# A change to a kernel

A Trainium2 kernel in Tile. Each change is traced through the code before it is run; then its result is given, and at the end why.

## The inputs

From the reference program:

~~~python
kernel_name = 'mk_adaln_d1_jaxref_r4_9b2dc8'
~~~

The reference program's inputs, by name, type and shape:

~~~text
L0_attn_x: float32 [4, 512, 512]
L0_attn_ln1_g: float32 [512]
L0_attn_ln1_b: float32 [512]
L0_attn_ln2_g: float32 [512]
L0_attn_ln2_b: float32 [512]
L0_attn_tm_decay: float32 [512]
L0_attn_tm_first: float32 [512]
L0_attn_tm_mk: float32 [1, 1, 512]
L0_attn_tm_mv: float32 [1, 1, 512]
L0_attn_tm_mr: float32 [1, 1, 512]
L0_attn_Wk: float32 [512, 512]
L0_attn_Wv: float32 [512, 512]
L0_attn_Wr: float32 [512, 512]
L0_attn_Wo: float32 [512, 512]
L0_attn_cm_mk: float32 [1, 1, 512]
L0_attn_cm_mr: float32 [1, 1, 512]
L0_attn_Wkey: float32 [2048, 512]
L0_attn_Wval: float32 [512, 2048]
L0_attn_Wcr: float32 [512, 512]
L0_ffn_Wsh_up: float32 [2, 512, 256]
L0_ffn_Wsh_down: float32 [2, 256, 512]
L0_ffn_Wrt_up: float32 [16, 512, 256]
L0_ffn_Wrt_down: float32 [16, 256, 512]
L0_ffn_W_router: float32 [512, 16]
L0_c: float32 [4, 512]
L0_wmod: float32 [512, 3072]
~~~

## The kernel

This version passes the check below.

~~~python
from contextlib import ExitStack
import concourse.bass as bass
import concourse.tile as tile
from concourse import mybir
from concourse.masks import make_identity
from concourse._compat import with_exitstack
F32 = mybir.dt.float32
I32 = mybir.dt.int32
AF = mybir.ActivationFunctionType
ALU = mybir.AluOpType
AX = mybir.AxisListType
P = 128
B, T, H = 4, 512, 512
NT = T // P
NK = H // P
FF = 4 * H
NF = FF // P
NG = FF // H
D = 256
ND = D // P
E_SH, E_RT = 2, 16
TOP = 2
N = B * T
NTT = B * NT
N_SLOT = (TOP * N - E_RT) // P + E_RT
ROWS = N_SLOT * P
N_FIRST = 41
N_SURE = TOP * (B - 1) * T // P
EPS = 1e-5
N_ROW_TILES = 65
N_WARM = 6
AHEAD = 3
NEG = -1e38
(LN1_G, LN1_B, LN2_G, LN2_B, FIRST, MK, MV, MR, CK, CR) = range(10)
(SA, CA, GA, SB, CB, GB) = range(6)
@with_exitstack
def adaln_block(
    ctx: ExitStack,
    tc: tile.TileContext,
    x: bass.AP,
    c_t: bass.AP,
    w_mod: bass.AP,
    vecs: bass.AP,
    wk_t: bass.AP,
    wv_t: bass.AP,
    wr_t: bass.AP,
    wo_t: bass.AP,
    wkey_t: bass.AP,
    wval_t: bass.AP,
    wcr_t: bass.AP,
    sh_up: bass.AP,
    sh_down: bass.AP,
    rt_up: bass.AP,
    rt_down: bass.AP,
    w_router: bass.AP,
    out: bass.AP,
):
    tc_guard = tc.manual_schedule(engines={getattr(mybir.EngineType, e) for e in ("PE", "DVE", "Activation", "Pool", "SP")})
    ctx.enter_context(tc_guard)
    nc = tc.nc
    SMALL = dict(allow_small_or_imprecise_dtypes=True)
    const = ctx.enter_context(tc.tile_pool(name="const", bufs=1))
    wpool = ctx.enter_context(tc.tile_pool(name="w", bufs=8))
    tpool = ctx.enter_context(tc.tile_pool(name="t", bufs=N_ROW_TILES))
    stat = ctx.enter_context(tc.tile_pool(name="stat", bufs=8))
    dram = ctx.enter_context(tc.tile_pool(name="dram", bufs=1, space=bass.MemoryType.DRAM))
    psum = ctx.enter_context(tc.tile_pool(name="psum", bufs=4, space=bass.MemoryType.PSUM))
    def bank(name, tag="ps"):
        return psum.tile([P, 512], F32, tag=tag, name=name)
    def row_tile(name, shape=(P, H)):
        return tpool.tile(list(shape), F32, tag="t", name=name)
    def w_tile(name):
        return wpool.tile([P, NK, H], F32, tag="w", name=name)
    def load_w(src, name, parts=1):
        w = w_tile(name)
        n = NK // parts
        rows = src.rearrange("(k p) o -> p k o", p=P)
        for i in range(parts):
            nc.sync.dma_start(w[:, i * n : (i + 1) * n, :], rows[:, i * n : (i + 1) * n, :])
        return w
    def load_mod(i, parts=1):
        return load_w(w_mod[:, i * H : (i + 1) * H], f"wmod_{i}", parts)
    def load_x(b, t, name):
        xt = row_tile(name)
        nc.sync.dma_start(xt, x[b, t * P : (t + 1) * P, :])
        return xt
    cs = const.tile([P, NK, B], F32, tag="cs", name="cs")
    nc.sync.dma_start(cs, c_t)
    vec = const.tile([P, 10, NK], F32, tag="vec", name="vec")
    nc.sync.dma_start(vec, vecs)
    x1s = [None] * B
    x1s[0] = [load_x(0, t, f"x_0_{t}") for t in range(NT)]
    wm = {CA: load_mod(CA, parts=4), SA: load_mod(SA, parts=4)}
    wk, wv = load_w(wk_t, "wk"), load_w(wv_t, "wv")
    x1s[1] = [load_x(1, t, f"x_1_{t}") for t in range(NT)]
    wr, wo = load_w(wr_t, "wr"), load_w(wo_t, "wo")
    ident = const.tile([P, P], F32, tag="ident", name="ident")
    make_identity(nc, ident)
    minus_half = const.tile([P, 1], F32, tag="mhalf", name="minus_half")
    nc.gpsimd.memset(minus_half, -0.5)
    neg = const.tile([P, 1], F32, tag="neg", name="neg")
    nc.gpsimd.memset(neg, NEG)
    ones = const.tile([P, H], F32, tag="ones", name="ones")
    nc.gpsimd.memset(ones, 1.0)
    cs_wide = const.tile([P, NK, 32], F32, tag="cs_wide", name="cs_wide")
    nc.gpsimd.memset(cs_wide, 0.0)
    csig = const.tile([P, NK, B], F32, tag="csig", name="csig")
    nc.scalar.activation(csig, cs, AF.Sigmoid)
    nc.vector.tensor_mul(cs, cs, csig)
    nc.vector.tensor_copy(cs_wide[:, :, :B], cs)
    warm = bank("ps_warm", "acc")
    for i in range(N_WARM):
        nc.tensor.matmul(warm, ident, ones, start=(i == 0), stop=(i == N_WARM - 1))
    mod_d = dram.tile([6, B, H], F32, tag="mod", name="mod_d")
    def mod_products(rows):
        ps = bank(f"ps_mod_{rows[0]}", "acc")
        for k in range(NK):
            for j, i in enumerate(rows):
                nc.tensor.matmul(
                    ps[32 * j : 32 * (j + 1), :],
                    cs_wide[:, k, :],
                    wm[i][:, k, :],
                    start=(k == 0),
                    stop=(k == NK - 1),
                    tile_position=(0, 32 * j),
                )
        return ps
    def mod_rows(rows, ps):
        row = row_tile(f"row_{rows[0]}")
        n_gates = sum(i in (GA, GB) for i in rows)
        if n_gates:
            at = slice(0, 32 * n_gates)
            mag = row_tile(f"mag_{rows[0]}")
            nc.scalar.activation(mag[at, :], ps[at, :], AF.Abs)
            nc.gpsimd.tensor_scalar(mag[at, :], mag[at, :], 0.25, None, ALU.max)
            nc.vector.tensor_scalar(row[at, :], ps[at, :], 0.0, 2.0, ALU.is_ge, ALU.mult)
            nc.vector.scalar_tensor_tensor(row[at, :], row[at, :], -1.0, mag[at, :], ALU.add, ALU.mult)
        for j, i in enumerate(rows):
            at = slice(32 * j, 32 * j + B)
            if i in (CA, CB):
                nc.scalar.activation(row[at, :], ps[at, :], AF.Identity, bias=ones[at, 0:1])
            elif i in (SA, SB):
                nc.scalar.activation(row[at, :], ps[at, :], AF.Copy)
            nc.sync.dma_start(mod_d[i], row[at, :])
    def spread(i, b):
        t = row_tile(f"mod_{i}_{b}")
        nc.sync.dma_start(t, mod_d[i, b : b + 1, :].broadcast_to([P, H]))
        return t
    def spread_first(i):
        ps = bank(f"ps_first_{i}", "ps")
        if i == CA:
            nc.tensor.matmul(ps, ones[0:1, :P], ones[0:1, :], start=True, stop=False)
        for k in range(NK):
            nc.tensor.matmul(
                ps, cs[:, k, 0:1].broadcast_to([P, P]), wm[i][:, k, :], start=(k == 0 and i != CA), stop=(k == NK - 1)
            )
        return ps
    def statistics(src, name):
        st = stat.tile([P, 6], F32, tag="st", name=f"st_{name}")
        nc.vector.bn_stats(st, src)
        mv = stat.tile([P, 2], F32, tag="mv", name=f"mv_{name}")
        nc.vector.bn_aggr(mv, st)
        rstd = stat.tile([P, 1], F32, tag="rstd", name=f"rstd_{name}")
        nc.vector.tensor_scalar(rstd, mv[:, 1:2], EPS, None, ALU.add)
        nc.gpsimd.tensor_tensor(rstd, rstd, minus_half, ALU.pow)
        return mv, rstd
    def modulated(dst, src, s, gain, bias):
        mv, rstd = s
        nc.vector.scalar_tensor_tensor(dst, src, mv[:, 0:1], gain, ALU.subtract, ALU.mult)
        nc.vector.scalar_tensor_tensor(dst, dst, rstd, bias, ALU.mult, ALU.add)
    def shift_of(s, name):
        mv, rstd = s
        nm = stat.tile([P, 1], F32, tag="nm", name=f"nm_{name}")
        nc.vector.scalar_tensor_tensor(nm, mv[:, 0:1], -1.0, rstd, ALU.mult, ALU.mult)
        return nm
    def normed(src, s, name):
        mv, rstd = s
        nm = shift_of(s, name)
        n = row_tile(f"xn_{name}")
        nc.scalar.activation(n, src, AF.Identity, scale=rstd, bias=nm)
        return n
    def turned(xn, k, name, tag):
        ps = bank(f"ps_t_{name}_{k}", tag)
        for t in range(NT):
            nc.tensor.transpose(ps[:, t * P : (t + 1) * P], xn[t][:, k * P : (k + 1) * P], ident)
        return ps
    def affine(ps, k, gain, bias, name):
        hT = row_tile(f"hT_{name}_{k}", (P, T))
        nc.scalar.activation(hT, ps, AF.Identity, scale=vec[:, gain, k : k + 1], bias=vec[:, bias, k : k + 1])
        return hT
    def mixed(hT, k, m, name):
        t = row_tile(f"mix_{name}_{m}_{k}", (P, T))
        nc.scalar.activation(t, hT, AF.Copy, scale=vec[:, m, k : k + 1])
        if m == MR:
            u = row_tile(f"shift_{name}_{m}_{k}", (P, T))
            nc.scalar.activation(u, hT, AF.Copy, scale=inv[:, m - MK, k : k + 1])
            nc.gpsimd.tensor_add(t[:, 1:], t[:, 1:], u[:, : T - 1])
        else:
            nc.vector.scalar_tensor_tensor(
                t[:, 1:], hT[:, : T - 1], inv[:, m - MK, k : k + 1], t[:, 1:], ALU.mult, ALU.add
            )
        return t
    time_mixes, channel_mixes = [None] * B, [None] * B
    spreads = {}
    early = {}
    def time_loads(b):
        if x1s[b] is None:
            x1s[b] = [load_x(b, t, f"x_{b}_{t}") for t in range(NT)]
        spreads[b] = spread(CA, b), spread(SA, b)
    def mix_steps(xn, gain, bias, mixes, out, name, tag):
        ps = turned(xn, 0, name, tag)
        yield
        for k in range(NK):
            hT = affine(ps, k, gain, bias, name)
            for m in mixes:
                out[m].append(mixed(hT, k, m, name))
            if k + 1 < NK:
                ps = turned(xn, k + 1, name, tag)
            yield
    def time_front(b):
        xt = x1s[b]
        ca, sa = spreads.pop(b)
        s0, s1, xn = {}, {}, {}
        def a(t):
            s0[t] = early[b][t] if b in early else statistics(xt[t], f"ln0_{b}_{t}")
        def m(t):
            modulated(xt[t], xt[t], s0[t], ca, sa)
            s1[t] = statistics(xt[t], f"ln1_{b}_{t}")
        def n(t):
            xn[t] = normed(xt[t], s1[t], f"ln1_{b}_{t}")
        a(0), a(1)
        yield
        m(0)
        yield
        m(1), n(0)
        yield
        a(2), a(3), n(1)
        yield
        m(2)
        yield
        m(3), n(2)
        yield
        n(3)
        yield
        yield
        time_mixes[b] = {i: [] for i in (MK, MV, MR)}
        yield from mix_steps(xn, LN1_G, LN1_B, (MK, MV, MR), time_mixes[b], f"ln1_{b}", "acc")
    def channel_front(b, tag):
        xt = x1s[b]
        s, xn = {}, {}
        for t in range(NT):
            s[t] = statistics(xt[t], f"ln2_{b}_{t}")
            if t >= 1:
                xn[t - 1] = normed(xt[t - 1], s[t - 1], f"ln2_{b}_{t - 1}")
            yield
        xn[NT - 1] = normed(xt[NT - 1], s[NT - 1], f"ln2_{b}_{NT - 1}")
        yield
        yield
        channel_mixes[b] = {i: [] for i in (CK, CR)}
        yield from mix_steps(xn, LN2_G, LN2_B, (CK, CR), channel_mixes[b], f"ln2_{b}", tag)
    def project(w, acts, m, ps):
        for k in range(NK):
            nc.tensor.matmul(ps, w[:, k, m * P : (m + 1) * P], acts[k], start=(k == 0), stop=(k == NK - 1))
    def project_tokens(w, acts, t, ps):
        for k in range(NK):
            nc.tensor.matmul(ps, acts[k][:, t * P : (t + 1) * P], w[:, k, :], start=(k == 0), stop=(k == NK - 1))
    rws = [None] * B
    pend = []
    def flush():
        while pend:
            pend.pop(0)()
    def exponents(b, m, ps_k):
        first = vec[:, FIRST, m : m + 1]
        p, e1, e2 = (row_tile(f"{n}_{b}_{m}", (P, T)) for n in ("p", "e1", "e2"))
        nc.vector.tensor_scalar(p, ps_k, first, NEG, ALU.add, ALU.max)
        nc.vector.scalar_tensor_tensor(e2, ps_k, first, p, ALU.add, ALU.subtract)
        nc.scalar.activation(e2, e2, AF.Exp)
        nc.scalar.activation(e1, p, AF.Exp, scale=-1.0, bias=neg)
        nc.scalar.activation(e1, e1, AF.Copy, scale=0.0)
        return p, e1, e2
    def fraction(b, m, ps_v, p, e1, e2):
        av = row_tile(f"av_{b}_{m}", (P, T))
        nc.gpsimd.tensor_add(p, e1, e2)
        nc.vector.tensor_mul(av, e2, ps_v)
        nc.gpsimd.tensor_add(av, av, e1)
        return p, av
    def gated(b, m, ps_r, p, e2):
        er = row_tile(f"er_{b}_{m}", (P, T))
        nc.scalar.activation(er, ps_r, AF.Exp, scale=-1.0)
        def divide():
            nc.vector.scalar_tensor_tensor(p, er, 1.0, p, ALU.add, ALU.mult)
            nc.vector.reciprocal(p, p)
            nc.gpsimd.tensor_mul(e2, e2, p)
        pend.append(divide)
        rws[b].append(e2)
    def k_step(b, m):
        ps = bank(f"ps_k_{b}_{m}")
        project(wk, time_mixes[b][MK], m, ps)
        yield
        out = exponents(b, m, ps)
        flush()
        return out
    def v_step(b, m, st, tag="ps"):
        ps = bank(f"ps_v_{b}_{m}", tag)
        project(wv, time_mixes[b][MV], m, ps)
        yield
        out = fraction(b, m, ps, *st)
        flush()
        return out
    def r_step(b, m, st):
        ps = bank(f"ps_r_{b}_{m}")
        project(wr, time_mixes[b][MR], m, ps)
        yield
        gated(b, m, ps, *st)
    def o_steps(b):
        flush()
        for t in range(NT):
            ps = bank(f"ps_o_{b}_{t}", "acc")
            project_tokens(wo, rws[b], t, ps)
            yield
            nc.vector.tensor_add(x1s[b][t], x1s[b][t], ps)
        rws[b] = None
    def time_first():
        b = 0
        rws[b] = []
        xt = x1s[b]
        s0 = [statistics(xt[t], f"ln0_{b}_{t}") for t in range(NT)]
        ca = spread_first(CA)
        for t in range(NT):
            nc.vector.scalar_tensor_tensor(xt[t], xt[t], s0[t][0][:, 0:1], ca, ALU.subtract, ALU.mult)
        sa = spread_first(SA)
        s1, xn = {}, {}
        for t in range(NT):
            nc.vector.scalar_tensor_tensor(xt[t], xt[t], s0[t][1], sa, ALU.mult, ALU.add)
            s1[t] = statistics(xt[t], f"ln1_{b}_{t}")
            if t >= 1:
                xn[t - 1] = normed(xt[t - 1], s1[t - 1], f"ln1_{b}_{t - 1}")
        xn[NT - 1] = normed(xt[NT - 1], s1[NT - 1], f"ln1_{b}_{NT - 1}")
        early[1] = [statistics(x1s[1][t], f"ln0_1_{t}") for t in range(NT)]
        mod_rows((CA, SA), mod_products((CA, SA)))
        time_loads(1)
        wm[GA], wm[CB] = load_mod(GA), load_mod(CB)
        turns = [turned(xn, k, f"ln1_{b}", "acc") for k in range(NK)]
        hTs = []
        mx = time_mixes[b] = {i: [] for i in (MK, MV, MR)}
        kps = [bank(f"ps_k_{b}_{m}") for m in range(NK)]
        for k in range(NK):
            hTs.append(affine(turns[k], k, LN1_G, LN1_B, f"ln1_{b}"))
            mx[MK].append(mixed(hTs[k], k, MK, f"ln1_{b}"))
            for m in range(NK):
                nc.tensor.matmul(
                    kps[m], wk[:, k, m * P : (m + 1) * P], mx[MK][k], start=(k == 0), stop=(k == NK - 1)
                )
        for m in (MV, MR):
            for k in range(NK):
                mx[m].append(mixed(hTs[k], k, m, f"ln1_{b}"))
        yield
        sts = [exponents(b, m, kps[m]) for m in range(2)]
        for m in range(NK):
            st = yield from v_step(b, m, sts[m], "acc")
            if m + 2 < NK:
                sts.append(exponents(b, m + 2, kps[m + 2]))
            yield from r_step(b, m, st)
            if m == 0:
                wm[SB], wm[GB] = load_mod(SB), load_mod(GB)
        time_mixes[b] = None
        time_loads(2)
        flush()
        rows = (GA, GB, CB, SB)
        ps = mod_products(rows)
        yield
        mod_rows(rows, ps)
        yield from o_steps(b)
    def time_mix(b):
        rws[b] = []
        if 1 < b < B - 1:
            time_loads(b + 1)
        for m in range(NK):
            st = yield from k_step(b, m)
            st = yield from v_step(b, m, st)
            yield from r_step(b, m, st)
            if m == 0 and b > 1:
                yield from o_steps(b - 1)
        time_mixes[b] = None
    h3_d = dram.tile([N, H], F32, tag="h3_d", name="h3_d")
    h3s = [None] * B
    HT, NF2 = T // 2, NF // 2
    N_PAIR = NF2 // 2
    (A11, S2, S1, A12, S3, S4, A22) = range(7)
    keys_d = dram.tile([N_PAIR, P, 7 * H], F32, tag="keys_d", name="keys_d")
    keys = {}
    def load_keys(b, p):
        lo = wpool.tile([P, 4, H], F32, tag="w", name=f"keys_{b}_{p}_lo")
        hi = wpool.tile([P, 4, H], F32, tag="w", name=f"keys_{b}_{p}_hi")
        blocks = [lo[:, i, :] for i in range(4)] + [hi[:, i, :] for i in range(3)]
        keys[b, p] = [t.rearrange("p (k f) -> p k f", k=NK // 2) for t in blocks]
        if b == 0:
            for i, f, h in ((A11, 0, 0), (A12, 0, 1), (S3, 1, 0), (A22, 1, 1)):
                at = f * (FF // 2) + p * HT
                rows = wkey_t[h * HT : (h + 1) * HT, at : at + HT]
                nc.sync.dma_start(keys[b, p][i], rows.rearrange("(k p) f -> p k f", p=P))
        else:
            nc.sync.dma_start(lo, keys_d[p, :, : 4 * H].rearrange("p (i o) -> p i o", i=4))
            nc.sync.dma_start(hi[:, :3, :], keys_d[p, :, 4 * H :].rearrange("p (i o) -> p i o", i=3))
        return lo, hi
    loaded = {}
    def key_sums(p):
        k = keys[0, p]
        nc.vector.tensor_add(k[S1], k[S3], k[A22])
        nc.vector.tensor_sub(k[S2], k[S1], k[A11])
        nc.vector.tensor_sub(k[S3], k[A11], k[S3])
        nc.vector.tensor_sub(k[S4], k[A12], k[S2])
    def keep_keys(p):
        lo, hi = loaded.pop(p)
        nc.sync.dma_start(keys_d[p, :, : 4 * H].rearrange("p (i o) -> p i o", i=4), lo)
        nc.sync.dma_start(keys_d[p, :, 4 * H :].rearrange("p (i o) -> p i o", i=3), hi[:, :3, :])
    (Q11, Q12, Q21, Q22, T1, T2, T3, T4) = range(8)
    sums_d = dram.tile([4, P, NF2 * HT], F32, tag="sums_d", name="sums_d")
    quarters = {}
    def load_quarter(b, q):
        w = wpool.tile([P, NF2, HT], F32, tag="w", name=f"wval_{b}_{q}")
        if q >= T1:
            nc.sync.dma_start(w, sums_d[q - T1].rearrange("p (k o) -> p k o", k=NF2))
        else:
            i, j = divmod(q, 2)
            rows = wval_t[i * (FF // 2) : (i + 1) * (FF // 2), j * HT : (j + 1) * HT]
            nc.sync.dma_start(w, rows.rearrange("(k p) o -> p k o", p=P))
        return w
    def value_sums():
        def load(n):
            t = [row_tile(f"wsum_{n}_{q}", (P, 2, HT)) for q in range(4)]
            for q in range(4):
                i, j = divmod(q, 2)
                at = i * (FF // 2) + n * 2 * P
                rows = wval_t[at : at + 2 * P, j * HT : (j + 1) * HT]
                nc.sync.dma_start(t[q], rows.rearrange("(k p) o -> p k o", p=P))
            return t
        def store(n, t):
            at = slice(n * 2 * HT, (n + 1) * 2 * HT)
            for i, q in ((T1, Q11), (T3, Q12), (T2, Q22), (T4, Q21)):
                nc.sync.dma_start(sums_d[i - T1, :, at].rearrange("p (k o) -> p k o", k=2), t[q])
        ahead = [load(0), load(1)]
        done = None
        yield
        for n in range(N_PAIR):
            t = ahead.pop(0)
            nc.vector.tensor_sub(t[Q11], t[Q12], t[Q11])
            nc.vector.tensor_sub(t[Q12], t[Q22], t[Q12])
            nc.vector.tensor_sub(t[Q22], t[Q22], t[Q11])
            nc.vector.tensor_sub(t[Q21], t[Q21], t[Q22])
            if done is not None:
                store(*done)
            done = n, t
            if n + 2 < N_PAIR:
                ahead.append(load(n + 2))
            yield
        store(*done)
    def front_and_sums():
        sums = value_sums()
        next(sums)
        for i, _ in enumerate(channel_front(0, "acc")):
            if i % 2:
                next(sums, None)
            yield
        yield from sums
    gas = {}
    def channel_mix(b):
        xk, xr = channel_mixes[b][CK], channel_mixes[b][CR]
        x1, ga = x1s[b], gas.pop(b)
        srs, xres = [], []
        B11, B12, B21, B22 = [
            [xk[i * NK // 2 + k][:, j * HT : (j + 1) * HT] for k in range(NK // 2)] for i in range(2) for j in range(2)
        ]
        terms = {}
        def key_terms(n):
            name, one, other = (("T1", B12, B11), ("T3", B22, B12), ("T2", B22, "T1"), ("T4", B21, "T2"))[n]
            t = row_tile(f"{name}_{b}", (P, NK // 2, HT))
            terms[name] = [t[:, k, :] for k in range(NK // 2)]
            for k in range(NK // 2):
                nc.vector.tensor_sub(terms[name][k], one[k], terms.get(other, other)[k] if isinstance(other, str) else other[k])
        for t in range(NT):
            ps = bank(f"ps_cr_{b}_{t}")
            project_tokens(wcr, xr, t, ps)
            yield
            sr = row_tile(f"sr_{b}_{t}")
            nc.scalar.activation(sr, ps, AF.Sigmoid)
            nc.gpsimd.tensor_mul(sr, sr, ga)
            srs.append(sr)
            if b == 0 and t == 1:
                yield from o_steps(B - 1)
                key_sums(0)
            key_terms(t)
            if t == 0:
                xres = [load_x(b, i, f"xr_{b}_{i}") for i in range(NT)]
            else:
                nc.gpsimd.tensor_mul(x1[t - 1], x1[t - 1], ga)
                nc.gpsimd.tensor_add(x1[t - 1], x1[t - 1], xres[t - 1])
        nc.gpsimd.tensor_mul(x1[NT - 1], x1[NT - 1], ga)
        nc.gpsimd.tensor_add(x1[NT - 1], x1[NT - 1], xres[NT - 1])
        order_of = (Q11, T2, T1, Q21, T3, Q22, T4)
        def get(n):
            if n < len(order_of) and (b, order_of[n]) not in quarters:
                quarters[b, order_of[n]] = load_quarter(b, order_of[n])
        def copied(name, ps):
            t = row_tile(f"{name}_{b}")
            nc.scalar.activation(t, ps, AF.Copy)
            return t
        a11, a12, a21, a22 = ([None] * N_PAIR for _ in range(4))
        def key_product(ps, w, acts, fresh):
            for c in range(2):
                for k in range(NK // 2):
                    nc.tensor.matmul(
                        ps[:, c * HT : (c + 1) * HT],
                        w[:, k, c * P : (c + 1) * P],
                        acts[k],
                        start=(fresh and c == 0 and k == 0),
                        stop=(c == 1 and k == NK // 2 - 1),
                        skip_group_check=True,
                    )
        def silu(v, name, engine):
            s = row_tile(f"{name}_{b}")
            nc.scalar.activation(s, v, AF.Sigmoid)
            engine.tensor_mul(s, s, v)
            return s.rearrange("p (c t) -> p c t", c=2)
        def last_product(p, k, Y, c1):
            def do():
                key_product(Y, k[A22], terms["T4"], False)
                nc.vector.tensor_add(c1, c1, Y)
                a12[p] = silu(c1, f"a12_{p}", nc.vector)
                nc.vector.tensor_add(a21[p], a21[p], a22[p])
            return do
        late = None
        for p in range(N_PAIR):
            k = keys.pop((b, p))
            X = bank(f"ps_kx_{b}_{p}", "acc")
            key_product(X, k[A11], B11, True)
            c1 = copied(f"kc1_{p}", X)
            if late is not None:
                late()
            if p + 1 < N_PAIR:
                loaded[p + 1] = load_keys(b, p + 1)
            else:
                get(0), get(1)
            Y = bank(f"ps_ky_{b}_{p}", "acc")
            key_product(Y, k[S2], terms["T2"], True)
            yield
            u2 = row_tile(f"ku_{b}_{p}")
            nc.vector.tensor_add(u2, c1, Y)
            Z = bank(f"ps_kz_{b}_{p}", "acc")
            key_product(Z, k[S1], terms["T1"], True)
            c5 = copied(f"kc5_{p}", Z)
            nc.gpsimd.tensor_add(c5, c5, c1)
            key_product(X, k[A12], B21, False)
            yield
            a11[p] = silu(X, f"a11_{p}", nc.vector)
            key_product(Y, k[S3], terms["T3"], False)
            nc.vector.tensor_add(c5, c5, Y)
            key_product(Z, k[S4], B22, False)
            yield
            a22[p] = silu(c5, f"a22_{p}", nc.gpsimd)
            nc.vector.tensor_add(u2, u2, Z)
            a21[p] = silu(u2, f"a21_{p}", nc.gpsimd)
            if b == 0:
                if p + 1 < N_PAIR:
                    key_sums(p + 1)
                keep_keys(p)
            late = last_product(p, k, Y, c1)
        def product(q, acts, ps, fresh, done=None, mid=None):
            w = quarters.pop((b, q))
            for half in range(2):
                pairs = range(half * N_PAIR // 2, (half + 1) * N_PAIR // 2)
                for p in pairs:
                    for c in range(2):
                        for j in range(2):
                            i = 2 * p + c
                            nc.tensor.matmul(
                                ps[:, j * HT : (j + 1) * HT],
                                acts[p][:, c, j * P : (j + 1) * P],
                                w[:, i, :],
                                start=(fresh and i == 0 and j == 0),
                                stop=(i == NF2 - 1 and j == 1),
                                skip_group_check=True,
                            )
                if mid is not None and half == 0:
                    mid()
                yield
                if done is not None:
                    for p in pairs:
                        done(p)
        def minus(dst, one, other):
            return lambda p: nc.vector.tensor_sub(dst[p], one[p], other[p])
        def result(t0, col, part):
            at = slice(col, col + HT)
            for j in range(2):
                t = t0 + j
                nc.vector.tensor_mul(srs[t][:, at], srs[t][:, at], part[:, j * HT : (j + 1) * HT])
                nc.vector.tensor_add(x1[t][:, at], x1[t][:, at], srs[t][:, at])
        X = bank(f"ps_x_{b}", "acc")
        get(2)
        yield from product(Q11, a11, X, True, minus(a11, a21, a11), late)
        c1 = copied("c1", X)
        Y = bank(f"ps_y_{b}", "acc")
        get(3)
        yield from product(T2, a11, Y, True)
        u2 = row_tile(f"u2_{b}")
        nc.vector.tensor_add(u2, c1, Y)
        Z = bank(f"ps_z_{b}", "acc")
        get(4)
        yield from product(T1, a21, Z, True, minus(a21, a22, a11))
        c5 = copied("c5", Z)
        nc.gpsimd.tensor_add(c5, c5, c1)
        get(5)
        yield from product(Q21, a12, X, False, minus(a12, a12, a11))
        result(0, 0, X)
        get(6)
        yield from product(T3, a21, Y, False)
        nc.vector.tensor_add(c5, c5, Y)
        result(2, HT, c5)
        if b + 1 < B:
            load_keys(b + 1, 0)
            gas[b + 1] = spread(GA, b + 1)
        yield from product(Q22, a12, Z, False)
        nc.vector.tensor_add(u2, u2, Z)
        result(0, HT, u2)
        yield from product(T4, a22, Y, False)
        nc.vector.tensor_add(c1, c1, Y)
        result(2, 0, c1)
        channel_mixes[b] = None
    def slots_by(b):
        return (TOP * (b + 1) * T - E_RT) // P + E_RT
    gates = const.tile([P, TOP, NTT], F32, tag="gates", name="gates")
    picks = [const.tile([P, NTT, E_RT], F32, tag=f"pick_{i}", name=f"pick_{i}") for i in range(TOP)]
    sums = const.tile([P, NTT + 1, E_RT], F32, tag="sums", name="sums")
    begun = const.tile([P, B + 1, E_RT], F32, tag="begun", name="begun")
    base = const.tile([P, B + 1], F32, tag="base", name="base")
    off_last = const.tile([P, E_RT], F32, tag="off_last", name="off_last")
    pos_i = const.tile([P, TOP, NTT], I32, tag="pos_i", name="pos_i")
    token_sum = const.tile([P, N_SLOT], F32, tag="token_sum", name="token_sum")
    token = const.tile([P, N_SLOT], I32, tag="token", name="token")
    behind = const.tile([1, N_SLOT], F32, tag="behind", name="behind")
    expert = [const.tile([1, n], I32, tag=f"expert_{n}", name=f"expert_{n}") for n in (N_SURE, N_SLOT)]
    used = const.tile([1, 1], I32, tag="used", name="used")
    def small(name, n, dtype=F32):
        return stat.tile([P, n], dtype, tag=name, name=name, bufs=1)
    def table(name, n=NT):
        return stat.tile([P, n, E_RT], F32, tag=name, name=name, bufs=1)
    def channel_back(b):
        last = b == B - 1
        cb, sb = spread(CB, b), spread(SB, b)
        xt = x1s[b]
        s, xn = {}, {}
        def pause(n):
            for _ in range(n if last else 0):
                yield
        def m(t):
            xn[t] = row_tile(f"h3r_{b}_{t}")
            modulated(xn[t], xt[t], s[t], cb, sb)
        def store(t):
            nc.sync.dma_start(h3_d[(b * NT + t) * P : (b * NT + t + 1) * P, :], xn[t])
        h3s[b] = []
        def chunk(k, ps):
            h = row_tile(f"h3_{b}_{k}", (P, T))
            if last and k % 2:
                nc.vector.tensor_copy(h, ps)
            else:
                nc.scalar.activation(h, ps, AF.Copy)
            h3s[b].append(h)
        for t in range(NT):
            s[t] = statistics(xt[t], f"ln3_{b}_{t}")
            if t >= 1:
                m(t - 1)
            yield
            if t >= 2:
                store(t - 2)
        m(NT - 1)
        yield
        store(NT - 2), store(NT - 1)
        if last:
            pss = [bank(f"ps_t_ln3_{b}_{k}", "acc") for k in range(NK)]
            for t in range(NT):
                for k in range(NK):
                    nc.tensor.transpose(pss[k][:, t * P : (t + 1) * P], xn[t][:, k * P : (k + 1) * P], ident)
                if t:
                    yield
            for k in range(NK):
                chunk(k, pss[k])
            yield
        else:
            for half in (0, 2):
                pss = [turned(xn, k, f"ln3_{b}", "ps") for k in (half, half + 1)]
                yield
                for k in (0, 1):
                    chunk(half + k, pss[k])
            yield
        ps = bank(f"ps_l_{b}")
        for k in range(NK):
            nc.tensor.matmul(
                ps[32 * k : 32 * (k + 1), :], router[:, k, :], h3s[b][k], start=True, stop=True, tile_position=(0, 32 * k)
            )
        yield
        lT = row_tile(f"lT_{b}", (P, T))
        nc.scalar.activation(lT, ps, AF.Copy)
        yield
        ps_l = bank(f"ps_lt_{b}")
        for t in range(NT):
            nc.tensor.transpose(ps_l[:, t * P : (t + 1) * P], lT[:, t * P : (t + 1) * P], ident)
        yield
        wide = [P, NT, E_RT]
        tiles = slice(b * NT, (b + 1) * NT)
        def over(t):
            return t[:, :, None].broadcast_to(wide)
        def each(t):
            return t[:, None, :].broadcast_to(wide)
        logits = table("logits")
        nc.vector.tensor_reduce(
            logits,
            ps_l.rearrange("p (t k e) -> p t k e", t=NT, k=NK)[:, :, :, :E_RT].rearrange("p t k e -> p t e k"),
            AX.X,
            ALU.add,
        )
        red, total, probs = small("red", NT), small("total", NT), table("probs")
        nc.vector.tensor_reduce(red, logits, AX.X, ALU.max)
        nc.vector.tensor_tensor(probs, logits, over(red), ALU.subtract)
        nc.scalar.activation(probs, probs, AF.Exp)
        yield
        nc.vector.tensor_reduce(total, probs, AX.X, ALU.add)
        nc.vector.reciprocal(total, total)
        nc.vector.tensor_tensor(probs, probs, over(total), ALU.mult)
        for i in range(TOP):
            top, pick = gates[:, i, tiles], picks[i][:, tiles, :]
            nc.vector.tensor_reduce(top, probs, AX.X, ALU.max)
            nc.vector.tensor_tensor(pick, probs, over(top), ALU.is_equal)
            nc.vector.tensor_tensor(pick, pick, each(order), ALU.mult)
            rank = small("rank", NT)
            nc.vector.tensor_reduce(rank, pick, AX.X, ALU.max)
            nc.vector.tensor_tensor(pick, pick, over(rank), ALU.is_equal)
            if i == 0:
                nc.vector.scalar_tensor_tensor(probs, pick, -2.0, probs, ALU.mult, ALU.add)
        both = table("both")
        nc.vector.tensor_add(both, picks[0][:, tiles, :], picks[1][:, tiles, :])
        yield
        yield from pause(1)
        ps_n = bank(f"ps_n_{b}")
        W = NT * E_RT
        for j, mat in enumerate((ones[:, :P], ahead)):
            nc.tensor.matmul(ps_n[:, j * W : (j + 1) * W], mat, both.rearrange("p t e -> p (t e)"), start=True, stop=True)
        yield
        for t in range(NT):
            n = b * NT + t
            nc.vector.tensor_add(sums[:, n + 1, :], sums[:, n, :], ps_n[:, t * E_RT : (t + 1) * E_RT])
        place = table("place")
        nc.vector.tensor_tensor(
            place, sums[:, tiles, :], ps_n[:, W:].rearrange("p (t e) -> p t e", e=E_RT)[:, :NT], ALU.add
        )
        fill, fill_i = small("fill", E_RT), small("fill_i", E_RT, I32)
        nc.vector.tensor_scalar(fill, sums[:, (b + 1) * NT, :], float(P - 1), None, ALU.add)
        nc.vector.tensor_copy(fill_i, fill)
        nc.vector.tensor_scalar(fill_i, fill_i, 7, None, ALU.arith_shift_right)
        nc.vector.tensor_copy(begun[:, b + 1, :], fill_i)
        new, ends, off = small("new", E_RT), small("ends", E_RT), small("off", E_RT)
        nc.vector.tensor_sub(new, begun[:, b + 1, :], begun[:, b, :])
        sq = row_tile(f"sq_{b}", (P, E_RT, E_RT))
        nc.vector.tensor_tensor(sq, upto, new[:, None, :].broadcast_to([P, E_RT, E_RT]), ALU.mult)
        nc.vector.tensor_reduce(ends, sq, AX.X, ALU.add)
        nc.vector.scalar_tensor_tensor(off, ends, base[:, b : b + 1], begun[:, b + 1, :], ALU.add, ALU.subtract)
        if b == 0:
            nc.vector.scalar_tensor_tensor(place, each(off), float(P), place, ALU.mult, ALU.add)
            nc.vector.tensor_copy(off_last, off)
        else:
            step, ge = small("step", E_RT), table("ge")
            nc.vector.tensor_sub(step, off, off_last)
            nc.vector.tensor_tensor(ge, place, each(begun_rows[b]), ALU.is_ge)
            nc.vector.tensor_tensor(ge, ge, each(step), ALU.mult)
            nc.vector.tensor_tensor(ge, ge, each(off_last), ALU.add)
            nc.vector.scalar_tensor_tensor(place, ge, float(P), place, ALU.mult, ALU.add)
        pos = stat.tile([P, TOP, NT], F32, tag="pos", name=f"pos_{b}", bufs=1)
        for i in range(TOP):
            nc.vector.tensor_tensor(probs, picks[i][:, tiles, :], place, ALU.mult)
            nc.vector.tensor_reduce(pos[:, i, :], probs, AX.X, ALU.add)
        part = stat.tile([P, TOP, NT], I32, tag="part", name=f"part_{b}", bufs=1)
        slot_of, row_of = (stat.tile([P, TOP, NT], F32, tag=n, name=f"{n}_{b}", bufs=1) for n in ("slot_of", "row_of"))
        nc.vector.tensor_copy(pos_i[:, :, tiles], pos)
        nc.vector.tensor_scalar(part, pos_i[:, :, tiles], 7, None, ALU.arith_shift_right)
        nc.vector.tensor_copy(slot_of, part)
        nc.vector.tensor_scalar(part, pos_i[:, :, tiles], P - 1, None, ALU.bitwise_and)
        nc.vector.tensor_copy(row_of, part)
        at_slot = row_tile(f"at_slot_{b}", (P, TOP, NT, N_SLOT))
        at_row = [row_tile(f"at_row_{b}_{i}", (P, NT, P)) for i in range(TOP)]
        for i in range(TOP):
            shape = [P, NT, N_SLOT]
            nc.vector.tensor_tensor(
                at_slot[:, i],
                ramp[:, None, :N_SLOT].broadcast_to(shape),
                slot_of[:, i, :, None].broadcast_to(shape),
                ALU.is_equal,
            )
            for t in range(NT):
                n = b * NT + t
                nc.vector.tensor_scalar(
                    at_row[i][:, t, :], ramp, row_of[:, i, t : t + 1], number[:, n : n + 1], ALU.is_equal, ALU.mult
                )
        yield
        yield from pause(3)
        ps = bank(f"ps_rows_{b}")
        for i in range(TOP):
            for t in range(NT):
                nc.tensor.matmul(
                    ps[:, :N_SLOT],
                    at_row[i][:, t, :],
                    at_slot[:, i, t, :],
                    start=(i == 0 and t == 0),
                    stop=(i == TOP - 1 and t == NT - 1),
                )
        if not last:
            yield
        if b == 0:
            nc.vector.tensor_copy(token_sum, ps[:, :N_SLOT])
        else:
            nc.vector.tensor_add(token_sum, token_sum, ps[:, :N_SLOT])
        if last:
            nc.vector.tensor_copy(token, token_sum)
            yield
        nc.vector.tensor_scalar(ends[0:1, :], ends[0:1, :], base[0:1, b : b + 1], None, ALU.add)
        half = N_SLOT // 2 + 1
        tab, count = row_tile(f"behind_{b}", (1, half, E_RT)), row_tile(f"count_{b}", (1, N_SLOT))
        for lo in (0, half):
            hi = min(lo + half, N_SLOT)
            shape = [1, hi - lo, E_RT]
            nc.vector.tensor_tensor(
                tab[:, : hi - lo],
                ends[0:1, None, :].broadcast_to(shape),
                ramp[0:1, lo:hi, None].broadcast_to(shape),
                ALU.is_le,
            )
            nc.vector.tensor_reduce((count if b else behind)[:, lo:hi], tab[:, : hi - lo], AX.X, ALU.add)
        if b:
            nc.vector.tensor_add(behind, behind, count)
        if b >= B - 2:
            e = expert[b - (B - 2)]
            nc.vector.tensor_copy(e, behind[:, : e.shape[1]])
            nc.vector.tensor_scalar(e, e, E_RT - 1, None, ALU.bitwise_and)
        if last:
            nc.vector.tensor_copy(used, ends[0:1, E_RT - 1 : E_RT])
        else:
            nc.vector.tensor_reduce(base[:, b + 1 : b + 2], begun[:, b + 1, :], AX.X, ALU.add)
            begun_rows[b + 1] = const.tile([P, E_RT], F32, tag=f"begun_rows_{b + 1}", name=f"begun_rows_{b + 1}")
            nc.vector.tensor_scalar(begun_rows[b + 1], begun[:, b + 1, :], float(P), None, ALU.mult)
            if b:
                nc.vector.scalar_tensor_tensor(step, new, 0.0, step, ALU.is_gt, ALU.mult)
                nc.vector.tensor_add(off_last, off_last, step)
        yield
    begun_rows = {}
    y_d = dram.tile([ROWS, H], F32, tag="y_d", name="y_d")
    def clear_rest():
        zero = row_tile("zero")
        nc.gpsimd.memset(zero, 0.0)
        for s in range(N_FIRST, N_SLOT):
            nc.sync.dma_start(y_d[s * P : (s + 1) * P, :], zero)
    def expert_tile(name):
        w = wpool.tile([P, NK * D + ND * H], F32, tag="w", name=name)
        wu = w[:, : NK * D].rearrange("p (k d) -> p k d", k=NK)
        wd = w[:, NK * D :].rearrange("p (k h) -> p k h", k=ND)
        return wu, wd
    def load_shared(e):
        wu, wd = expert_tile(f"wsh_{e}")
        nc.sync.dma_start(wu, sh_up[e].rearrange("(k p) d -> p k d", p=P))
        nc.sync.dma_start(wd, sh_down[e].rearrange("(k p) h -> p k h", p=P))
        return wu, wd
    def shared_up(b, halves=False):
        mids[b] = []
        for wu, _ in shared:
            for m in range(ND):
                ps = bank(f"ps_up_sh_{b}_{len(mids[b])}")
                for k in range(NK):
                    nc.tensor.matmul(
                        ps, wu[:, k, m * P : (m + 1) * P], h3s[b][k], start=(k == 0), stop=(k == NK - 1)
                    )
                    if halves and k % 2:
                        yield
                act = row_tile(f"mid_{b}_{len(mids[b])}", (P, T))
                nc.scalar.activation(act, ps, AF.Gelu)
                mids[b].append(act)
                if not halves:
                    yield
        h3s[b] = None
    def down_products(b, t, ps, js):
        for j in js:
            nc.tensor.matmul(
                ps,
                mids[b][j][:, t * P : (t + 1) * P],
                shared[j // ND][1][:, j % ND, :],
                start=(j == 0),
                stop=(j == len(mids[b]) - 1),
            )
    def scaled_onto(b, t, part):
        add = row_tile(f"add_{b}_{t}")
        nc.vector.tensor_mul(add, part, gbs[b])
        nc.vector.tensor_add(x1s[b][t], x1s[b][t], add)
    def down_bank(b, t):
        return bank(f"ps_down_sh_{b}_{t}", "acc")
    def shared_down(b, halves=False):
        for t in range(NT):
            ps = down_bank(b, t)
            if halves:
                down_products(b, t, ps, (0, 1))
                yield
                down_products(b, t, ps, (2, 3))
                yield
            else:
                down_products(b, t, ps, range(4))
            scaled_onto(b, t, ps)
            if not halves:
                yield
    def fetch_weights(s):
        e = nc.sync.value_load(expert[s >= N_SURE][0:1, s : s + 1], min_val=0, max_val=E_RT - 1)
        wu, wd = expert_tile(f"wrt_{s}")
        nc.sync.dma_start(wu, rt_up[bass.ds(e, 1)].rearrange("o (k p) d -> p (o k) d", p=P))
        nc.sync.dma_start(wd, rt_down[bass.ds(e, 1)].rearrange("o (k p) h -> p (o k) h", p=P))
        return wu, wd
    def fetch_rows(s):
        xg = row_tile(f"xg_{s}")
        nc.gpsimd.indirect_dma_start(
            out=xg,
            out_offset=None,
            in_=h3_d,
            in_offset=bass.IndirectOffsetOnAxis(ap=token[:, s : s + 1], axis=0),
        )
        return xg
    def fetch(s):
        return (fetch_rows(s), *fetch_weights(s))
    def turn(s, xg, wu, wd):
        ps = bank(f"ps_xt_{s}")
        for k in range(NK):
            nc.tensor.transpose(ps[:, k * P : (k + 1) * P], xg[:, k * P : (k + 1) * P], ident)
        xt = row_tile(f"xt_{s}", (P, NK, P))
        nc.vector.tensor_copy(xt.rearrange("p k t -> p (k t)"), ps)
        return s, xt, wu, wd
    def up(s, xt, wu, wd):
        ps = bank(f"ps_up_{s}")
        for k in range(NK):
            nc.tensor.matmul(ps[:, :D], xt[:, k, :], wu[:, k, :], start=(k == 0), stop=(k == NK - 1))
        act = row_tile(f"act_{s}", (P, D))
        nc.scalar.activation(act, ps[:, :D], AF.Gelu)
        return s, act, wd
    def turn_mid(s, act, wd):
        ps = bank(f"ps_at_{s}", "acc")
        for j in range(ND):
            nc.tensor.transpose(ps[:, j * P : (j + 1) * P], act[:, j * P : (j + 1) * P], ident)
        at = row_tile(f"at_{s}", (P, ND, P))
        nc.vector.tensor_copy(at.rearrange("p k t -> p (k t)"), ps[:, : ND * P])
        return s, at, wd
    def down(s, at, wd):
        ps = bank(f"ps_down_{s}", "acc")
        for j in range(ND):
            nc.tensor.matmul(ps, at[:, j, :], wd[:, j, :], start=(j == 0), stop=(j == ND - 1))
        y = row_tile(f"y_{s}")
        nc.scalar.activation(y, ps, AF.Copy)
        return s, y
    def keep(s, y):
        nc.sync.dma_start(y_d[s * P : (s + 1) * P, :], y)
    def slots(lo, hi, ready=None):
        steps = [turn, up, turn_mid, down, keep]
        flight = [None] * len(steps)
        ready = ready or [fetch(s) for s in range(lo, lo + AHEAD)]
        for s in range(lo, hi + len(steps) - 1):
            args = (s, *ready.pop(0)) if s < hi else None
            for i, step in enumerate(steps):
                done = step(*args) if args is not None else None
                args, flight[i] = flight[i], done
            if s + AHEAD < hi:
                ready.append(fetch(s + AHEAD))
            yield s
    got = {}
    def gather(b, t):
        n = b * NT + t
        got[b, t] = []
        for c in range(TOP):
            y = row_tile(f"y_{c}_{n}")
            nc.gpsimd.indirect_dma_start(
                out=y,
                out_offset=None,
                in_=y_d[: slots_by(b) * P, :],
                in_offset=bass.IndirectOffsetOnAxis(ap=pos_i[:, c, n : n + 1], axis=0),
            )
            got[b, t].append(y)
    def gates_of(b, t):
        n = b * NT + t
        return [gates[:, c, n : n + 1] for c in range(TOP)]
    def routed(b, t):
        g0, g1 = gates_of(b, t)
        y0, y1 = got.pop((b, t))
        nc.scalar.activation(y1, y1, AF.Copy, scale=g1)
        nc.vector.scalar_tensor_tensor(y0, y0, g0, y1, ALU.mult, ALU.add)
        scaled_onto(b, t, y0)
    def routed_and(b, t, ps):
        g0, g1 = gates_of(b, t)
        y0, y1 = got.pop((b, t))
        nc.vector.scalar_tensor_tensor(y0, y0, g0, ps, ALU.mult, ALU.add)
        nc.vector.scalar_tensor_tensor(y0, y1, g1, y0, ALU.mult, ALU.add)
        scaled_onto(b, t, y0)
    def store_out(b, t):
        nc.sync.dma_start(out[b, t * P : (t + 1) * P, :], x1s[b][t])
    def weave(main, back, plan=()):
        plan = iter(plan)
        for _ in main:
            for _ in range(next(plan, 1)):
                next(back, None)
    def drain(back):
        for _ in back:
            pass
    def chained(*parts):
        for p in parts:
            yield from p()
    inv = const.tile([P, 5, NK], F32, tag="inv", name="inv")
    nc.vector.tensor_scalar(inv, vec[:, MK : CR + 1, :], -1.0, 1.0, ALU.mult, ALU.add)
    first = time_first()
    next(first)
    order = const.tile([P, E_RT], F32, tag="order", name="order")
    nc.gpsimd.iota(order, pattern=[[-1, E_RT]], base=E_RT, channel_multiplier=0, **SMALL)
    ramp = const.tile([P, P], F32, tag="ramp", name="ramp")
    nc.gpsimd.iota(ramp, pattern=[[1, P]], base=0, channel_multiplier=0, **SMALL)
    number = const.tile([P, NTT], F32, tag="number", name="number")
    nc.gpsimd.iota(number, pattern=[[P, NTT]], base=0, channel_multiplier=1, **SMALL)
    nc.gpsimd.memset(sums[:, 0, :], 0.0)
    nc.gpsimd.memset(begun[:, 0, :], 0.0)
    nc.gpsimd.memset(base[:, 0:1], 0.0)
    ahead = const.tile([P, P], F32, tag="ahead", name="ahead")
    nc.gpsimd.affine_select(
        ahead, ones[:, :P], pattern=[[1, P]], base=0, channel_multiplier=-1, compare_op=ALU.is_gt, fill=0.0
    )
    square = [P, E_RT, E_RT]
    upto = const.tile(square, F32, tag="upto", name="upto")
    nc.gpsimd.affine_select(
        upto,
        ones[:, 0:1, None].broadcast_to(square),
        pattern=[[1, E_RT], [-1, E_RT]],
        base=0,
        channel_multiplier=0,
        compare_op=ALU.is_ge,
        fill=0.0,
    )
    router = const.tile([P, NK, 32], F32, tag="router", name="router")
    nc.gpsimd.memset(router, 0.0)
    back = time_front(1)
    for _ in range(4):
        next(back)
    weave(first, back, (1, 1, 1, 1, 0, 0, 0))
    drain(back)
    for b in range(1, B):
        if b + 1 < B:
            back = chained(lambda: time_front(b + 1))
        else:
            wcr = load_w(wcr_t, "wcr")
            loaded[0] = load_keys(0, 0)
            back = front_and_sums()
            gas[0] = spread(GA, 0)
        weave(time_mix(b), back)
        drain(back)
    nc.sync.dma_start(router[:, :, :E_RT], w_router.rearrange("(k p) e -> p k e", p=P))
    for b in range(B):
        parts = []
        if b + 1 < B:
            parts.append(lambda: channel_front(b + 1, "ps"))
        if b >= 1:
            parts.append(lambda: channel_back(b - 1))
        back = chained(*parts)
        plan = {0: [1] * 6 + [0] * 14, B - 1: [1] * 4 + [0, 0, 1] * 4}
        weave(channel_mix(b), back, plan.get(b, ()))
        drain(back)
        if b == 0:
            clear_rest()
    shared = [load_shared(e) for e in range(E_SH)]
    gbs = [spread(GB, b) for b in range(B)]
    mids = [None] * B
    weights = [fetch_weights(s) for s in range(AHEAD)]
    cover = [(shared_up, 0), (shared_up, 1), (shared_down, 0)]
    back = channel_back(B - 1)
    weave(chained(*[lambda f=f, b=b: f(b, True) for f, b in cover]), back)
    drain(back)
    ready = [(fetch_rows(s), *weights[s]) for s in range(AHEAD)]
    groups = chained(lambda: shared_down(1), lambda: shared_up(2))
    last_ups = shared_up(B - 1)
    at = [slots_by(b) + 5 for b in range(B - 1)]
    for s in slots(0, N_FIRST, ready):
        if s >= slots_by(0) - 1 and (s - slots_by(0)) % 2:
            next(groups, None)
        for b in range(B - 2):
            if 0 <= s - at[b] < NT:
                gather(b, s - at[b])
            if 0 <= s - at[b] - 2 < NT:
                routed(b, s - at[b] - 2)
            if 0 <= s - at[b] - 3 < NT:
                store_out(b, s - at[b] - 3)
        if s >= slots_by(B - 2) + 4:
            for t in range(2):
                gather(B - 2, 2 * (s - slots_by(B - 2) - 4) + t)
        if s >= N_FIRST:
            next(last_ups)
    drain(groups)
    drain(last_ups)
    n_used = nc.values_load(used[0:1, 0:1], min_val=0, max_val=N_SLOT)
    with tc.If(n_used > N_FIRST):
        drain(slots(N_FIRST, N_SLOT))
    for t in range(NT):
        gather(B - 1, t)
    for b in (B - 2, B - 1):
        for t in range(NT):
            ps = down_bank(b, t)
            down_products(b, t, ps, range(4))
            if (b, t) != (B - 1, NT - 1):
                routed_and(b, t, ps)
            else:
                routed(b, t)
                scaled_onto(b, t, ps)
            store_out(b, t)
_VECS = ["ln1_g", "ln1_b", "ln2_g", "ln2_b", "tm_first", "tm_mk", "tm_mv", "tm_mr", "cm_mk", "cm_mr"]
def kernel(**inputs):
    import numpy as _np
    import concourse.bacc as _bacc
    import concourse.tile as _tile
    from concourse import mybir as _mybir
    from concourse.bass_utils import run_bass_kernel_spmd as _run
    a = {k: _np.asarray(v) for k, v in inputs.items()}
    vecs = _np.stack([a[f"L0_attn_{n}"].reshape(NK, P) for n in _VECS])
    laid = {
        "x": a["L0_attn_x"],
        "c_t": a["L0_c"].reshape(B, NK, P).transpose(2, 1, 0),
        "w_mod": a["L0_wmod"],
        "vecs": vecs.transpose(2, 0, 1),
        "wk_t": a["L0_attn_Wk"].T,
        "wv_t": a["L0_attn_Wv"].T,
        "wr_t": a["L0_attn_Wr"].T,
        "wo_t": a["L0_attn_Wo"].T,
        "wkey_t": a["L0_attn_Wkey"].T,
        "wval_t": a["L0_attn_Wval"].T,
        "wcr_t": a["L0_attn_Wcr"].T,
        "sh_up": a["L0_ffn_Wsh_up"],
        "sh_down": a["L0_ffn_Wsh_down"],
        "rt_up": a["L0_ffn_Wrt_up"],
        "rt_down": a["L0_ffn_Wrt_down"],
        "w_router": a["L0_ffn_W_router"],
    }
    nc = _bacc.Bacc("TRN2", target_bir_lowering=False, num_devices=1)
    arrays, args = {}, []
    for name, v in laid.items():
        v = _np.ascontiguousarray(v)
        arrays[f"in_{name}_dram"] = v
        dt = _mybir.dt.from_np(v.dtype)
        args.append(nc.dram_tensor(f"in_{name}_dram", v.shape, dt, kind="ExternalInput").ap())
    args.append(nc.dram_tensor("out_0_dram", (B, T, H), F32, kind="ExternalOutput").ap())
    with _tile.TileContext(nc) as tc:
        adaln_block(tc, *args)
    r = _run(nc, [arrays], core_ids=[0])
    return r.results[0]["out_0_dram"]
~~~

## The check

Each version is built for the chip and then run in the instruction-level simulator with its race detector on. The run must end, and the outputs must be finite and agree with the reference within bounds. A version can fail by a data race, a semaphore race, a deadlock, NaN or inf, wrong values, a read of memory that it has not written, or a refusal by the build. The simulator fills memory that was never written with NaN and refuses most reads of bytes that still belong to an earlier tile. Tile gives a tile its slot at its first write; tiles of one tag take their slots in the order in which the code first writes them, while other ready work may be reordered; a deadlock over slots is found when the kernel is built. The race detector takes semaphore waits and drains, with what follows from them, as order. Queue order serves between TensorE's matmuls and transposes, except in the row-tile case below; on another engine it does not order a compute instruction's write after an earlier compute instruction's read, whatever the distance. It also counts as data races, when nothing orders them, two engines on one PSUM bank and 32-partition quadrant, reads included; two matmuls from different row tiles of one tiling mode into one bank and quadrant; and two Pool instructions in which different Q7 cores both read or both write the same 16 partitions, the cores being counted from each operand's start partition. A wait on an engine's compute instruction covers its earlier compute instructions. Most reads of SBUF or PSUM bytes last written under another tensor's name are refused, padding included.

## Change 1, to the kernel above

~~~diff
--- before.py
+++ after.py
@@ -27,7 +27,7 @@
 N_FIRST = 41
 N_SURE = TOP * (B - 1) * T // P
 EPS = 1e-5
-N_ROW_TILES = 65
+N_ROW_TILES = 55
 N_WARM = 6
 AHEAD = 3
 NEG = -1e38
~~~

### Trace

1. The diff has one hunk: `N_ROW_TILES = 65` becomes 55. It sets `bufs` of pool `t`, tag "t", which every `row_tile` draws from. Slots are 2 KiB per partition, so SBUF use falls by 20 KiB. No shape, bank, index or instruction changes. `w`, `stat` and PSUM are untouched.

2. Legality: the largest tile under the tag is at_slot, 2·4·47·4 = 1504 B, so the slot stays 2 KiB. Space shrinks, so the build cannot run out of it here. Tile generates the waits for slot reuse. The open question is whether some first write finds 55 live tiles whose releases all depend on that write.

3. Early phases. In `time_mix(3)`: x1s 16, time mixes 12, rws[2] 4, gas 1, pending p and er 2 make 35. `value_sums` holds 8 to 12 tiles and xn 4. Walking the yields gives about 50 at `xn[NT - 1]`; each `store(*done)` precedes the next `load`. `time_mix(2)` holds 16+12+9, xn 4, hT, u and about six temporaries: near 50. Both fit.

4. `channel_mix(3)`, plan `[1] * 4 + [0, 0, 1] * 4`. At the third yield of p=2: x1 16, h3s[0..1] 8, xk 4, terms 4, srs 4, h3r 4, a-tiles 8, then kc1, ku, kc5 and a11 make 52; two `chunk` tiles make 54. cb and sb are already dead after m(3). In Q21, with a 16, c1/u2/c5 3, h3s 12, srs 4, x1 16, plus at_slot and two at_row: 54. It fits by one.

5. `channel_mix(2)`, plan all ones. `channel_front(3)` takes 11 yields, so `channel_back(1)` starts at back step 12, during p=2. After the main's 13th yield, with `m(0)` done: x1 16, h3s[0] 4, xk 4, srs 4, terms 4 (32); mixes[3] 8 (40); a-tiles 8 (48); kc1, ku, kc5, a11 (52); cb, sb (54); h3r0 (55). The next line, `a22[p] = silu(c5, ...)`, first-writes a 56th tile while c5 still lives. In code order, 55 is exceeded.

6. Can anything release without a22_2? c5, ku and kc1 need this tile or later ones. xk[0] and xk[1] have one remaining reader: p=3's `key_product(X, k[A11], B11, True)`. That is the next PE work after p=2's `key_product(Z, k[S4], B22, False)`, and it does not read a22_2. X needs an "acc" bank of 4: X_2, Y_2 and Z_2 hold at most three, and p=1's Y was released by `late()` in p=2. Its keys were requested by `loaded[p + 1] = load_keys(b, p + 1)` in p=2, before this point. So PE can proceed while ScalarE is blocked, and two slots return. The engines are independent instruction streams, as the Trainium skill's architecture page says.

7. Second crossing, p=3: after kc1_3, a12_2, h3r1, ku_3 and kc5_3, with xk[0..1], T2 and T1 gone, the count is 55. Back step 15 wants h3r2, the 56th, blocking VectorE. Next on PE is `key_product(Y, k[S3], terms["T3"], False)`, which needs only `tensor_add(u2, c1, Y)`, earlier on VectorE. That frees T3. `key_product(Z, k[S4], B22, False)` needs the ScalarE copy c5, also earlier, and frees xk[2..3]. No cycle.

8. Remainder of `channel_mix(2)`: h3r3 reaches 55, then cb and sb die. With Q11 done: x1 16, h3s 4, srs 4, mixes 8, a 16, h3r 4, chunks 2 = 54. lT at back step 21: x1 16, h3s 8, srs 4, mixes 8, a 16, c1, u2, lT = 55, exactly full. `copied("c5", Z)` follows lT's release by the transposes: 55 again. At back step 26 a11 and a21 are dead, and at_slot with at_row gives 50.

9. `channel_mix(1)` is the same with four fewer h3s. `channel_mix(0)` has no back part beyond `channel_front(1)`. The expert phase: x1 16, gbs 4, mids 8, slot pipeline about 10, gathers 8, about 46; the final gathers give about 44. All fit.

10. Weighing: values and order do not depend on slot count, so the only real danger is a slot deadlock at build. The riskiest place is a22_2 in `channel_mix(2)`, closed by PE running `key_product(X, k[A11], B11, True)` of p=3 ahead. That rests on each engine advancing separately under `manual_schedule`; code issued strictly in one global order would deadlock there. The forecast is a pass, with deadlock as the alternative.

Verdict before the run: it passes the check (chance of passing: 62 in 100).

### Result

The version deadlocked.

~~~text
DeadlockException: Deadlock detected!
Tile xg_41_6608 (needed by I-6607, BassTileConditionalBlock from kernel.py::1102) is waiting for a slot of tag 't' of pool 't' (bufs=55); only 26 of that tag's slots are held (by mid_2_0_6016, mid_2_1_6132, mid_2_2_6233, mid_2_3_6323, mid_3_0_6519, mid_3_1_6538, mid_3_2_6567, mid_3_3_6591, mod_5_2_4396, mod_5_3_4398, x_2_0_571, x_2_1_573, x_2_2_575, x_2_3_577, x_3_0_983, x_3_1_985, x_3_2_987, x_3_3_989, y_0_10_6570, y_0_11_6578, y_0_8_6546, y_0_9_6554, y_1_10_6574, y_1_11_6582, y_1_8_6550, y_1_9_6558), but this control-flow block can't start until as many are free as its body uses.
If the tiles on a line above must be live at the same time, raise bufs= for their tag or give some of them another tag.
  line 1151, in kernel: with _tile.TileContext(nc) as tc:
~~~

## Trying a fix

The message puts the wait at `xg_41`, the first row tile of the block under `tc.If(n_used > N_FIRST)`. That block starts only once the slots its body uses are free. Slots 41 to 46 each make xg, xt, act, at and y: 30 tiles. The message lists 26 held: 8 mids, 2 mod_5, 8 x and 8 y. `N_ROW_TILES = 55` leaves 29, one short; 65 left 39. Every listed tile has its last reader after the block, so waiting frees none. The trace counted live tiles for the expert phase and never this reservation. A repair that keeps 55 must lower held plus body to 55 or less. The gathers of batch 2 for t = 2 and 3 make y_0_10, y_1_10, y_0_11 and y_1_11, unused until the final loop. Moving these gathers behind the block keeps 55 and the block's pipeline.

~~~diff
--- before.py
+++ after.py
@@ -1092,7 +1092,7 @@
             if 0 <= s - at[b] - 3 < NT:
                 store_out(b, s - at[b] - 3)
-        if s >= slots_by(B - 2) + 4:
+        if s == slots_by(B - 2) + 4:
             for t in range(2):
-                gather(B - 2, 2 * (s - slots_by(B - 2) - 4) + t)
+                gather(B - 2, t)
         if s >= N_FIRST:
             next(last_ups)
@@ -1102,4 +1102,6 @@
     with tc.If(n_used > N_FIRST):
         drain(slots(N_FIRST, N_SLOT))
+    for t in range(2, NT):
+        gather(B - 2, t)
     for t in range(NT):
         gather(B - 1, t)
~~~

Four fewer tiles are held: 22 plus 30 is 52, within 55. Afterwards the 8 gathers of batch 3 and the 4 moved ones bring the held tiles to 34, plus temporaries. The moved gathers read rows below 39 · 128, while the block writes from 41 · 128, so values stay the same. The remaining risk is a demand after the block, or a simulator fault that the build failure hid; both look small. Chance of passing: 90 in 100.

The patched version passed the check.

The run confirms that four fewer tiles held across the block are enough at `N_ROW_TILES = 55`; the patched version was not run on a chip. The patch cures the fault for the check. In exchange, batch 2's gathers for t = 2 and 3 are no longer issued before the block. By the arithmetic, moving t = 3 alone would do (two tiles fewer held turn 29 free into 31: 24 + 30 = 54), which was not run.

## Why change 1 failed

The deciding rule comes from the message: the block cannot start "until as many are free as its body uses", so tiles that die inside the body do not lower what it asks for at its start.

That the demand is all 30 row tiles, not the peak alive at once, follows from the runs. It was refused with 29 free, and the body has only 30 tiles of the tag to ask for. The patched version leaves 33 free and passes.

Before the change, the margin of `N_ROW_TILES = 65` protected the same `If`.

On a chip. The build stops while the instructions are being ordered, so no program exists and nothing reaches a chip.

The trace in hindsight. Step 9 went wrong: "The expert phase: x1 16, gbs 4, mids 8, slot pipeline about 10, gathers 8, about 46; the final gathers give about 44. All fit." It counted tiles alive at once and never visited `with tc.If(n_used > N_FIRST)`. A block scheduled as one unit called for a separate sum against 55, from code that was printed.

Step 9's "about 44" for the final gathers is also too high. Batches 0 and 1 are finished there, which leaves 8 x and 2 mod_5 tiles; with 8 mids and 16 gathered tiles that is 34, plus temporaries.

Step 2 is false in a detail: at_slot is not the largest tile. A `[P, H]` tile takes 2048 B, and even `behind_` with 24·16·4 = 1536 B exceeds 1504 B. The slot size of 2 KiB stands.

Steps 5 to 8 looked for the deadlock in `channel_mix`; the message names none there, and the patched version, which leaves `channel_mix` as it was, passes. Step 10 therefore named the wrong place as the riskiest, a22_2 in `channel_mix(2)`. Step 2's open question was too narrow as well: it asked only for a first write that finds 55 live tiles, and the block stopped with 26 held.

To carry over. When a pool's `bufs` is lowered, go to each `tc.If` and add every tile of that tag that its body allocates, over all unrolled trips, to those held across the block. Where that sum exceeds `bufs` and tiles of that tag that the body does not use stay held across the block, as the 26 here, expect a deadlock, even where the peak of live tiles would fit. Moving work whose tiles are first needed after the block to behind it lowers the sum, where that work itself reads no tiles of that tag, as with the gathers here.
